# A change to a kernel

A Trainium2 kernel in raw Bass. Each change is traced through the code before it is run; then its result is given, and at the end why.

## The inputs

From the reference program:

~~~python
kernel_name = 'mk_lm_tower_d1_tok_ids1024_r4_1a19a5'
~~~

The reference program's inputs, by name, type and shape:

~~~text
x: int32 [32, 128]
mask_BS_i1_0: int32 [32, 128]
L0_tok_emb: float32 [28, 256]
L0_tok_pca_lookup: float32 [28, 20]
L0_tok_proj_w: float32 [20, 256]
L0_tok_proj_b: float32 [256]
L0_tok_fus_w: float32 [512, 256]
L0_tok_fus_b: float32 [256]
L0_tok_ln_g: float32 [256]
L0_tok_ln_b: float32 [256]
L0_attn_Wq: float32 [256, 16, 64]
L0_attn_bq: float32 [16, 64]
L0_attn_Wk: float32 [256, 16, 64]
L0_attn_bk: float32 [16, 64]
L0_attn_Wv: float32 [256, 16, 64]
L0_attn_bv: float32 [16, 64]
L0_attn_Wo: float32 [16, 64, 256]
L0_attn_bo: float32 [256]
L0_attn_gamma: float32 [256]
L0_attn_beta: float32 [256]
L0_ffn_wg: float32 [256, 16]
L0_ffn_bg: float32 [16]
L0_ffn_w1: float32 [16, 256, 64]
L0_ffn_b1: float32 [16, 64]
L0_ffn_w2: float32 [16, 64, 256]
L0_ffn_b2: float32 [16, 256]
L0_ffn_gamma: float32 [256]
L0_ffn_beta: float32 [256]
~~~

## The kernel

This version passes the check below. Parts that the changes do not touch are left out, as marked.

~~~python
from contextlib import ExitStack
import numpy as np
import concourse.bass as bass
from concourse import mybir
F32 = mybir.dt.float32
F16 = mybir.dt.float16
I32 = mybir.dt.int32
ALU = mybir.AluOpType
ACT = mybir.ActivationFunctionType
AX = mybir.AxisListType
P = 128
B, S, D = 32, 128, 256
V = 28
H, K = 16, 64
E, FP = 16, 64
KC = D // P
HD = H * K // P
NJ = E * FP // P
UD = 64
R2, ONE, SHIFT = 2 * V, 2 * V + 1, 2 * V + 2
GB = 4
NG = B // GB
TAKE = S // 2
T_SCALE = 16.0
G_SCALE = 16.0
Y_SCALE = 16.0
W_SCALE = 64.0
X_SCALE = 64.0
MASK_BIG = 32768.0
INPUTS = {
# ... lines 31 to 43 left out
    def __init__(self, pair, off):
        self.pair, self.off, self.par = pair, off, off % 2
    def plus(self, n):
        return At(self.pair, self.off + n)
    def val(self, times=1, add=0):
        return self.pair * (2 * times) + (times * self.off + add)
    def half(self, times=1, add=0):
        return self.pair * times + (times * (self.off // 2) + add)
    def from_(self, n):
        return not isinstance(self.pair, int) or 2 * self.pair + self.off >= n
def build(nc, d, out):
    with ExitStack() as ctx:
        def sb(name, shape, dt=F32, scope=ctx):
            return scope.enter_context(nc.sbuf_tensor("s_" + name, shape, dt))
        def sem(name):
            return ctx.enter_context(nc.semaphore(name))
# ... lines 60 to 65 left out
        w1s = sb("w1s", [P, 2, KC, E * FP], F16)
        w2s = sb("w2s", [P, 2, NJ, D], F16)
        wgs = sb("wgs", [P, 2, KC, E], F16)
        b1T = sb("b1T", [P, NJ])
        b2s = sb("b2s", [P, D], F16)
        expert_of = sb("expert_of", [P, NJ, P], F16)
        mhalf = sb("mhalf", [P, B])
        eps_y, eps_x, eps_z = (sb(n, [P, 1]) for n in ("eps_y", "eps_x", "eps_z"))
        gp = sb("gp", [P, 2, 4, 2, UD], F16)
        zh, zl = sb("zh", [P, HD, D], F16), sb("zl", [P, HD, D], F16)
        mr = sb("mr", [P, D], F16)
        ub = sb("ub", [P, B, 2, P], F16)
        uf = sb("uf", [P, B, UD])
        ones = sb("ones", [P, UD])
        psum = [ctx.enter_context(nc.psum_tensor(f"ps{n}", [P, 512], F32)) for n in range(8)]
        met = sem("met")
        def both(t):
            return t.rearrange("p a b -> p (a b)")
        one = ctx.enter_context(ExitStack())
        def sb1(name, shape, dt=F32):
            return sb(name, shape, dt, one)
# ... lines 87 to 116 left out
            sem(n) for n in ("in_tok", "in_tab", "in_row", "in_qkv", "in_qk_b", "in_wo", "in_w12", "in_lnb", "in_bo",
                             "in_b2"))
        zeroed = sem("zeroed")
        ids_ok, hot_ok, masked_ok = sem("ids_ok"), sem("hot_ok"), sem("masked_ok")
        cnt_ready, len_ok, shares_ok = sem("cnt_ready"), sem("len_ok"), sem("shares_ok")
        pp_ready, lhs_ok, tab_ready = sem("pp_ready"), sem("lhs_ok"), sem("tab_ready")
        tab_step, tts_ok = sem("tab_step"), sem("tts_ok")
        m_ok, mt_ready, mt_ok = sem("m_ok"), sem("mt_ready"), sem("mt_ok")
        mhi_ok = sem("mhi_ok")
        qkv_ready, qkv_ok, g_ready, ghi_ok, glo_ok, z_ready, zhi_ok, z_ok = (
            sem(n) for n in ("qkv_ready", "qkv_ok", "g_ready", "ghi_ok", "glo_ok", "z_ready", "zhi_ok", "z_ok"))
        w_hi = sem("w_hi")
        st_a, t_a, hi_a, lo_a, f_a, sq_a = (sem(n) for n in ("st_a", "t_a", "hi_a", "lo_a", "f_a", "sq_a"))
        var_ok, r1_ok = sem("var_ok"), sem("r1_ok")
        f_b, h_b, bn_b, ag_b, mv_b, tok_b = (sem(n) for n in ("f_b", "h_b", "bn_b", "ag_b", "mv_b", "tok_b"))
        v2_ok, r2_ok, r12_ok, u_ok = sem("v2_ok"), sem("r2_ok"), sem("r12_ok"), sem("u_ok")
        st_c, t_c, hi_c, lo_c = (sem(n) for n in ("st_c", "t_c", "hi_c", "lo_c"))
        stage_w = stage[:].rearrange("p a (c n) -> p a c n", c=KC)
        wo_v = stage[:, 3, :].rearrange("p (c n) -> p c n", c=HD)
        w1_v = stage2[:, 0, :].rearrange("p (c n) -> p c n", c=KC)
# ... lines 137 to 141 left out
        G_PARTS = [(hf, ab, m) for hf in range(2) for ab in range(2) for m in range(2)]
        Z_BANKS = [(0, 2), (1, 3), (4, 6), (5, 7)]
        def g_part(hf, ab, m):
            c = (4 * hf + 2 * ab) * UD
            return psum[m][0:UD, c:c + 2 * UD].rearrange("p (t u) -> p t u", t=2)
        with nc.Block() as block:
# ... lines 148 to 197 left out
                def stage_rows(g, done, sem_out):
                    if g.from_(2):
                        pool.wait_ge(done, g.val(1, -1))
                    for c in range(2):
                        nc.gpsimd.tensor_copy(stg[:, g.par, :, c, :], uf_g[:, g.val()]).then_inc(sem_out, 1)
# ... lines 203 to 212 left out
                def add_beta(b):
                    pool.wait_ge(h_b, b.val(1, 1))
                    nc.gpsimd.tensor_tensor(tok[:, b.val(), :], ht[:, b.par, :], be1_b[:], ALU.add).then_inc(tok_b, 1)
# ... lines 216 to 234 left out
                def hi_part(g, t_sem, out_sem):
                    act.wait_ge(t_sem, g.val(1, 1))
                    nc.scalar.activation(ub_g[:, g.val(), :, 0, :], psum[2 + g.par][:].rearrange("p (f t) -> p f t", f=GB),
                                         ACT.Copy).then_inc(out_sem, 1)
                def squares(b, bank):
                    act.wait_ge(f_a, b.val(1, 1))
                    if b.from_(1):
                        act.wait_ge(sq_a, b.val())
                    nc.scalar.activation(sq[:], psum[bank][:, 0:D], ACT.Square,
                                         accum_out=ssq[:, bass.ds(b.val(), 1)]).then_inc(sq_a, 1)
                def hi_and_squares(g, gb):
                    hi_part(g, t_a, hi_a)
                    for f in range(GB):
                        squares(At(gb, g.off * GB + f), 4 + f)
# ... lines 249 to 264 left out
            def _(dve):
                def bcast(t, n):
                    return t.rearrange("p (b o) -> p b o", o=1).to_broadcast([P, B, n])
# ... lines 268 to 279 left out
                for c in range(KC):
                    nc.vector.tensor_copy(lhs_t[:, KC + c, 0:V], proj_bT[:, c:c + 1].to_broadcast([P, V])).then_inc(lhs_ok, 1)
                    nc.vector.tensor_copy(lhs_t[:, KC + c, V:2 * V], psum[7][:, c * V:(c + 1) * V]).then_inc(lhs_ok, 1)
                dve.wait_ge(cnt_ready, 1)
                for n in range(2):
                    nc.vector.tensor_scalar(cnt_len[:, 16 * n:16 * n + 16].rearrange("p (b o) -> p b o", o=1),
                                            cnt_ps[n][:, :, V:V + 1], 1.0, None, ALU.max).then_inc(len_ok, 1)
                dve.wait_ge(len_ok, 2)
                nc.vector.reciprocal(share[:], cnt_len[:]).then_inc(len_ok, 1)
# ... lines 289 to 297 left out
                dve.wait_ge(tab_step, 1)
                nc.vector.tensor_scalar(msum[0:2 * V, 1:2], msum[0:2 * V, 0:1], -1.0 / D, None, ALU.mult).then_inc(tab_step, 1)
                dve.wait_ge(tab_step, 2)
                nc.vector.tensor_scalar(tt[0:2 * V, 0, :], tab, msum[0:2 * V, 1:2], None, ALU.add).then_inc(tab_step, 1)
                dve.wait_ge(tab_step, 3)
                dve.wait_ge(in_row, 48)
                nc.vector.tensor_tensor(tt[0:2 * V, 1, :], tt[0:2 * V, 0, :], g_b[0:2 * V, :], ALU.mult).then_inc(tab_step, 1)
                dve.wait_ge(tts_ok, 1)
                nc.vector.scalar_tensor_tensor(out=both(tts[UD:P]), in0=both(tt[:]), scalar=T_SCALE, in1=both(tts[0:UD]),
                                               op0=ALU.mult, op1=ALU.subtract).then_inc(tts_ok, 1)
                dve.wait_ge(in_lnb, 16)
                nc.vector.tensor_copy(mb[0:2 * V, :], tt[0:2 * V, 1, :]).then_inc(tab_step, 1)
                dve.wait_ge(tab_step, 5)
                nc.vector.reduce_sum(msum[:, 2:3], mb[:], AX.X).then_inc(tab_step, 1)
                dve.wait_ge(tab_step, 6)
                nc.vector.tensor_scalar(msum[:, 3:4], msum[:, 2:3], -1.0 / D, None, ALU.mult).then_inc(tab_step, 1)
                dve.wait_ge(tab_step, 7)
                nc.vector.tensor_scalar(mbo[:], mb[:], msum[:, 3:4], None, ALU.add).then_inc(m_ok, 1)
                def lo_part(g, hi_sem, out_sem):
                    dve.wait_ge(hi_sem, g.val(1, 1))
                    nc.vector.tensor_tensor(ub_g[:, g.val(), :, 1, :],
                                            psum[2 + g.par][:].rearrange("p (f t) -> p f t", f=GB),
                                            ub_g[:, g.val(), :, 0, :], ALU.subtract).then_inc(out_sem, 1)
                with dve.Fori(0, NG // 2) as k:
                    for g in range(2):
                        lo_part(At(k, g), hi_a, lo_a)
                dve.wait_ge(mt_ready, 1)
                nc.vector.tensor_copy(both(mt[:]), psum[7][:, 0:KC * UD]).then_inc(mt_ok, 1)
                dve.wait_ge(mhi_ok, 1)
                nc.vector.scalar_tensor_tensor(out=mr[UD:P, :], in0=mbo[:], scalar=Y_SCALE, in1=mr[0:UD, :],
                                               op0=ALU.mult, op1=ALU.subtract).then_inc(mhi_ok, 1)
                dve.wait_ge(in_qk_b, 48)
                for n in range(3):
                    dve.wait_ge(qkv_ready, n + 1)
                    src = psum[4 + n][:].rearrange("p (c u) -> p c u", c=HD)
                    nc.vector.tensor_copy(qkv_t[:, n], src).then_inc(qkv_ok, 1)
                    dve.wait_ge(qkv_ok, 2 * n + 1)
                    nc.vector.tensor_copy(qkv_t[:, n, :, ONE:ONE + 1], bT[:, n, :].rearrange("p (c o) -> p c o", o=1))\
                        .then_inc(qkv_ok, 1)
                dve.wait_ge(ghi_ok, len(G_PARTS))
                for hf, ab, m in G_PARTS:
                    nc.vector.scalar_tensor_tensor(out=gp[UD:P, hf, m::2, ab, :], in0=g_part(hf, ab, m),
                                                   scalar=G_SCALE * K ** -0.5, in1=gp[0:UD, hf, m::2, ab, :],
                                                   op0=ALU.mult, op1=ALU.subtract).then_inc(glo_ok, 1)
                for n in range(4):
                    dve.wait_ge(z_ready, n + 1)
                    zc = slice(Z_BANKS[n][0], Z_BANKS[n][1] + 1, 2)
                    zp = psum[4 + n % 3][:].rearrange("p (a n) -> p a n", a=2)
                    nc.vector.tensor_scalar(zh[:, zc, :], zp, Y_SCALE, None, ALU.mult).then_inc(zhi_ok, 1)
                    dve.wait_ge(zhi_ok, n + 1)
                    nc.vector.scalar_tensor_tensor(out=zl[:, zc, :], in0=zp, scalar=Y_SCALE, in1=zh[:, zc, :],
                                                   op0=ALU.mult, op1=ALU.subtract).then_inc(z_ok, 1)
                dve.wait_ge(in_w12, 48)
                dve.wait_ge(in_b2, 16 * 8)
                dve.wait_ge(zeroed, 8)
                parts = ((both(w1s[:, 0]), both(w1s[:, 1]), stage2[:, 0, :]), (both(w2s[:, 0]), both(w2s[:, 1]), stage2[:, 1, :]),
                         (both(wgs[:, 0]), both(wgs[:, 1]), both(wg_f[:])))
                for n, (hi, lo, src) in enumerate(parts):
                    nc.vector.tensor_scalar(hi, src, W_SCALE, None, ALU.mult).then_inc(w_hi, 1)
                for r in (32, 64):
                    nc.vector.tensor_scalar(b2s[r:r + E, :], b2_f[r:r + E, :], W_SCALE, None, ALU.mult).then_inc(w_hi, 1)
                for n, (hi, lo, src) in enumerate(parts):
                    dve.wait_ge(w_hi, n + 1)
                    nc.vector.scalar_tensor_tensor(out=lo, in0=src, scalar=W_SCALE, in1=hi, op0=ALU.mult,
                                                   op1=ALU.subtract).then_inc(w_hi, 1)
                dve.wait_ge(w_hi, 5)
                nc.vector.scalar_tensor_tensor(out=b2s[64:64 + E, :], in0=b2_f[64:64 + E, :], scalar=W_SCALE,
                                               in1=b2s[64:64 + E, :], op0=ALU.mult, op1=ALU.subtract).then_inc(w_hi, 1)
                dve.wait_ge(r1_ok, 1)
                def h_of(b):
                    dve.wait_ge(f_b, b.val(1, 1))
                    if b.from_(2):
                        dve.wait_ge(tok_b, b.val(1, -1))
                    nc.vector.scalar_tensor_tensor(out=ht[:, b.par, :], in0=psum[4 + b.off % 4][:, 0:D],
                                                   scalar=r1[:, bass.ds(b.val(), 1)], in1=b_b[:],
                                                   op0=ALU.mult, op1=ALU.add).then_inc(h_b, 1)
                def stats_of(b):
                    dve.wait_ge(h_b, b.val(1, 1))
                    nc.vector.bn_stats(bst[:, b.par, :], ht[:, b.par, :]).then_inc(bn_b, 1)
                    dve.wait_ge(met, 1)
                    dve.wait_ge(bn_b, b.val(1, 1))
                    nc.vector.bn_aggr(mvh[:, b.par, :], bst[:, b.par, :]).then_inc(ag_b, 1)
                    dve.wait_ge(ag_b, b.val(1, 1))
                    nc.vector.tensor_copy(vh[:, bass.ds(b.val(), 1)], mvh[:, b.par, 1:2]).then_inc(mv_b, 1)
# ... lines 382 to 400 left out
            def _(pe):
# ... lines 402 to 413 left out
                for c in range(2 * KC):
                    nc.tensor.matmul(psum[6][0:UD, 0:D], lhs_t[:, c, :], fus_w[:, c, :], start=(c == 0), stop=False)
                nc.tensor.matmul(psum[6][0:UD, 0:D], row1[:], fus_b[:], start=False, stop=True).then_inc(tab_ready, 1)
                def transposes(g, staged, hi_sem, lo_sem, done):
                    pe.wait_ge(staged, g.val(2, 2))
                    if g.from_(2):
                        pe.wait_ge(lo_sem, g.val(1, -1))
                    for f in range(GB):
                        tp = nc.tensor.transpose(psum[2 + g.par][:, f * P:(f + 1) * P],
                                                 stg[:, g.par, f, :, :].rearrange("p c u -> p (c u)"), ident[:])
                    tp.then_inc(done, 1)
                def table_rows(b, bank, col, done):
                    for part in range(2):
                        mm = nc.tensor.matmul(psum[bank][:, 0:D], ub[:, b.val(), part, :], tts[:, col, :],
                                              start=(part == 0), stop=(part == 1))
                    mm.then_inc(done, 1)
                def group_a(g):
                    transposes(g, st_a, hi_a, lo_a, t_a)
                def group_f(g, gb):
                    pe.wait_ge(lo_a, g.val(1, 1))
                    for f in range(GB):
                        b = At(gb, (g.off * GB) + f)
                        if g.from_(1):
                            pe.wait_ge(sq_a, b.val(1, 1 - GB))
                        table_rows(b, 4 + f, 0, f_a)
# ... lines 439 to 455 left out
                for n in range(3):
                    for c in range(HD):
                        for kc in range(KC):
                            mm = nc.tensor.matmul(psum[4 + n][:, c * UD:(c + 1) * UD], stage_w[:, n, kc, c * P:(c + 1) * P],
                                                  mt[:, kc, :], start=(kc == 0), stop=(kc == KC - 1))
                    mm.then_inc(qkv_ready, 1)
                pe.wait_ge(qkv_ok, 6)
                for h in range(H):
                    k0 = K * (h % 2)
                    mm = nc.tensor.matmul(psum[h % 2][0:UD, (h // 2) * UD:(h // 2 + 1) * UD], qkv_t[k0:k0 + K, 0, h // 2, :],
                                          qkv_t[k0:k0 + K, 1, h // 2, :], start=True, stop=True)
                    if h >= H - 2:
                        mm.then_inc(g_ready, 1)
                pe.wait_ge(in_wo, 16)
                for n, chunks in enumerate(Z_BANKS):
                    if n >= 3:
                        pe.wait_ge(z_ok, n - 2)
                    for m, p in enumerate(chunks):
                        for ab in range(2):
                            h = 8 * (p // 4) + 4 * ab + p % 4
                            k0 = K * (h % 2)
                            mm = nc.tensor.matmul(psum[4 + n % 3][ab * UD:(ab + 1) * UD, m * D:(m + 1) * D],
                                                  qkv_t[k0:k0 + K, 2, h // 2, :], wo_v[k0:k0 + K, h // 2, :],
                                                  start=True, stop=True)
                    mm.then_inc(z_ready, 1)
                pe.wait_ge(z_ok, 4)
                for b in range(GB):
                    table_rows(At(0, b), 4 + b, 1, f_b)
# ... lines 484 to 495 left out
        two = ctx.enter_context(ExitStack())
        def sb2(name, shape, dt=F32):
            return sb(name, shape, dt, two)
        uh, ul = sb2("uh", [P, B, UD], F16), sb2("ul", [P, B, UD], F16)
        qh, ql = sb2("qh", [P, 2, 2, 4, P], F16), sb2("ql", [P, 2, 2, 4, P], F16)
        pf = sb2("pf", [P, 4, 512])
        ph, pl = sb2("ph", [P, 2, H, P], F16), sb2("pl", [P, 2, H, P], F16)
        mx = sb2("mx", [P, 2, H])
        mrow = sb2("mrow", [H, 2, P], F16)
        rsum = sb2("rsum", [P, 2, 8])
        cn = sb2("cn", [P, 2, 4, P])
        cth, ctl = sb2("cth", [P, 2, HD, P], F16), sb2("ctl", [P, 2, HD, P], F16)
        bsy, mvy = sb2("bsy", [P, 2, 6]), sb2("mvy", [P, 2, 2])
        vy, ry = sb2("vy", [P, 2]), sb2("ry", [P, 2])
        ytmp = sb2("ytmp", [P, 2, D])
        bsx = sb2("bsx", [P, 2, 6])
        vx, rx, negm = sb2("vx", [P, 2]), sb2("rx", [P, 2]), sb2("negm", [P, 2])
        xc = sb2("xc", [P, 2, D])
        A, ST, CB, MISC, YB = psum[0:2], psum[2:4], psum[4:6], psum[6], psum[7]
        shift_in = [sem(f"shift_in{n}") for n in range(2)]
        uh_ok, ul_ok = sem("uh_ok"), sem("ul_ok")
        q_ready, sm_ready, st_ready, mt2_ready, pv_ready, t_ready, y_ready, xt_ready, lg_ready = (
            sem(n) for n in ("q_ready", "sm_ready", "st_ready", "mt2_ready", "pv_ready", "t_ready", "y_ready", "xt_ready",
                             "lg_ready"))
        qhi_done, exp_done, phi_done, chi_done, mrow_done, xhi_done = (
            sem(n) for n in ("qhi_done", "exp_done", "phi_done", "chi_done", "mrow_done", "xhi_done"))
        qlo_done, max_done, rs_done, cn_done, clo_done, bsy_done, ystat, y_read, h2_done, bsx_done, xstat, xlo_done, lg_done = (
            sem(n) for n in ("qlo_done", "max_done", "rs_done", "cn_done", "clo_done", "bsy_done", "ystat", "y_read", "h2_done",
                             "bsx_done", "xstat", "xlo_done", "lg_done"))
        plo_done, vy_done, ry_done, vx_done, rx_done, neg_done, x_done = (
            sem(n) for n in ("plo_done", "vy_done", "ry_done", "vx_done", "rx_done", "neg_done", "x_done"))
        def flat(t):
            return t.rearrange("p t q -> p (t q)")
        def has(b):
            return 0 <= b < B
        STEPS = range(-2, B + 3)
        with nc.Block() as block:
            @block.sync
            def _(sp):
                def shift_rows(b):
                    sp.wait_ge(mrow_done, b + 1)
                    for ab in range(2):
                        r = ab * UD + SHIFT
                        sp.dma_start(qh[r:r + 1, b % 2].rearrange("o f t q -> o (f t) q"),
                                     mrow[8 * ab:8 * ab + 8, b % 2, :]).then_inc(shift_in[b % 2], 16)
                for b in range(B):
                    shift_rows(b)
            @block.gpsimd
            def _(pool):
                nc.gpsimd.tensor_copy(uh[:], uf[:]).then_inc(uh_ok, 1)
                pool.wait_ge(uh_ok, 1)
                nc.gpsimd.tensor_tensor(ul[:], uf[:], uh[:], ALU.subtract).then_inc(ul_ok, 1)
                def probs_lo(b, j):
                    pool.wait_ge(phi_done, 4 * b + j + 1)
                    if b >= 2:
                        pool.wait_ge(pv_ready, 2 * (b - 2) + j // 2 + 1)
                    nc.gpsimd.tensor_tensor(flat(pl[:, b % 2, 4 * j:4 * j + 4, :]), pf[:, j, :],
                                            flat(ph[:, b % 2, 4 * j:4 * j + 4, :]), ALU.subtract).then_inc(plo_done, 1)
                def root_y(b):
                    p = b % 2
                    pool.wait_ge(ystat, b + 1)
                    nc.gpsimd.tensor_tensor(vy[:, p:p + 1], mvy[:, p, 1:2], eps_y[:], ALU.add).then_inc(vy_done, 1)
                    pool.wait_ge(vy_done, b + 1)
                    nc.gpsimd.tensor_tensor(ry[:, p:p + 1], vy[:, p:p + 1], mhalf[:, 0:1], ALU.pow).then_inc(ry_done, 1)
                def x_rows(b):
                    p = b % 2
                    pool.wait_ge(xstat, b + 1)
                    nc.gpsimd.tensor_tensor(vx[:, p:p + 1], mvx[:, b, 1:2], eps_x[:], ALU.add).then_inc(vx_done, 1)
                    nc.gpsimd.tensor_scalar(negm[:, p:p + 1], mvx[:, b, 0:1], -1.0, 0.0, ALU.mult, ALU.add).then_inc(neg_done, 1)
# ... lines 565 to 584 left out
            def _(act):
                nc.scalar.preload_act_table(ACT.Exp)
                def q_hi(b, hf):
                    act.wait_ge(q_ready, 2 * b + hf + 1)
                    if b >= 2:
                        act.wait_ge(st_ready, 2 * (b - 2) + hf + 1)
                    nc.scalar.activation(flat(qh[:, b % 2, hf]), A[hf][:], ACT.Copy, scale=1.0 / G_SCALE).then_inc(qhi_done, 1)
                def exps(b, j):
                    act.wait_ge(st_ready, 2 * b + j // 2 + 1)
                    if b >= 1:
                        act.wait_ge(plo_done, 4 * (b - 1) + j + 1)
                    nc.scalar.activation(pf[:, j, :], ST[j % 2][:], ACT.Exp).then_inc(exp_done, 1)
                def probs_hi(b, j):
                    act.wait_ge(exp_done, 4 * b + j + 1)
                    if b >= 2:
                        act.wait_ge(pv_ready, 2 * (b - 2) + j // 2 + 1)
                    nc.scalar.activation(flat(ph[:, b % 2, 4 * j:4 * j + 4, :]), pf[:, j, :], ACT.Copy).then_inc(phi_done, 1)
                def context_hi(b, hf):
                    act.wait_ge(t_ready, 2 * b + hf + 1)
                    if b >= 2:
                        act.wait_ge(y_ready, b - 1)
                    nc.scalar.activation(flat(cth[:, b % 2, 4 * hf:4 * hf + 4, :]), CB[hf][:], ACT.Copy).then_inc(chi_done, 1)
                def max_row(b):
                    act.wait_ge(mt2_ready, b + 1)
                    if b >= 2:
                        act.wait_ge(shift_in[b % 2], 32 * (b // 2))
                    nc.scalar.activation(mrow[:, b % 2, :], MISC[0:H, 0:P], ACT.Copy, scale=-1.0).then_inc(mrow_done, 1)
                def x_hi(b):
                    act.wait_ge(xt_ready, b + 1)
                    nc.scalar.activation(xt_all[:, b, 0].rearrange("p c t -> p (c t)"), MISC[:, 0:D], ACT.Copy)\
                        .then_inc(xhi_done, 1)
# ... lines 616 to 638 left out
            def _(dve):
                def q_lo(b, hf):
                    dve.wait_ge(qhi_done, 2 * b + hf + 1)
                    if b >= 2:
                        dve.wait_ge(st_ready, 2 * (b - 2) + hf + 1)
                    nc.vector.scalar_tensor_tensor(out=flat(ql[:, b % 2, hf]), in0=A[hf][:], scalar=1.0 / G_SCALE,
                                                   in1=flat(qh[:, b % 2, hf]), op0=ALU.mult, op1=ALU.subtract)\
                        .then_inc(qlo_done, 1)
                def maxima(b, hf):
                    for ab in range(2):
                        dve.wait_ge(sm_ready, 2 * b + hf + 1)
                        if b >= 2:
                            dve.wait_ge(mt2_ready, b - 1)
                        c = 8 * ab + 4 * hf
                        nc.vector.tensor_reduce(mx[:, b % 2, c:c + 4], A[ab][:].rearrange("p (h k) -> p h k", h=4), AX.X,
                                                ALU.max).then_inc(max_done, 1)
                def context(b, hf):
                    dve.wait_ge(pv_ready, 2 * b + hf + 1)
                    c = CB[hf][:].rearrange("p (h u) -> p h u", u=UD)
                    r = rsum[:, hf].rearrange("p (h o) -> p h o", o=1)
                    nc.vector.reciprocal(r, c[:, :, ONE:ONE + 1]).then_inc(rs_done, 1)
                    dve.wait_ge(rs_done, 2 * b + hf + 1)
                    if b >= 1:
                        dve.wait_ge(t_ready, 2 * (b - 1) + hf + 1)
                    nc.vector.tensor_tensor(cn[:, hf].rearrange("p t (a u) -> p (t a) u", u=UD), c,
                                            r.to_broadcast([P, 8, UD]), ALU.mult).then_inc(cn_done, 1)
                def context_lo(b, hf):
                    dve.wait_ge(chi_done, 2 * b + hf + 1)
                    if b >= 2:
                        dve.wait_ge(y_ready, b - 1)
                    nc.vector.tensor_tensor(flat(ctl[:, b % 2, 4 * hf:4 * hf + 4, :]), CB[hf][:],
                                            flat(cth[:, b % 2, 4 * hf:4 * hf + 4, :]), ALU.subtract).then_inc(clo_done, 1)
                def output_stats(b):
                    dve.wait_ge(y_ready, b + 1)
                    nc.vector.bn_stats(bsy[:, b % 2, :], YB[:, 0:D]).then_inc(bsy_done, 1)
                    dve.wait_ge(bsy_done, b + 1)
                    if b >= 2:
                        dve.wait_ge(h2_done, b - 1)
                    nc.vector.bn_aggr(mvy[:, b % 2, :], bsy[:, b % 2, :]).then_inc(ystat, 1)
                def y_scaled(b):
                    dve.wait_ge(ystat, b + 1)
                    nc.vector.scalar_tensor_tensor(out=ytmp[:, b % 2, :], in0=YB[:, 0:D], scalar=mvy[:, b % 2, 0:1],
                                                   in1=ga1_b[:], op0=ALU.subtract, op1=ALU.mult).then_inc(y_read, 1)
                def h2(b):
                    dve.wait_ge(y_read, b + 1)
                    dve.wait_ge(ry_done, b + 1)
                    nc.vector.scalar_tensor_tensor(out=tok[:, b, :], in0=ytmp[:, b % 2, :], scalar=ry[:, b % 2:b % 2 + 1],
                                                   in1=tok[:, b, :], op0=ALU.mult, op1=ALU.add).then_inc(h2_done, 1)
                def x_stats(b):
                    dve.wait_ge(h2_done, b + 1)
                    nc.vector.bn_stats(bsx[:, b % 2, :], tok[:, b, :]).then_inc(bsx_done, 1)
                    dve.wait_ge(bsx_done, b + 1)
                    nc.vector.bn_aggr(mvx[:, b, :], bsx[:, b % 2, :]).then_inc(xstat, 1)
                def x_lo(b):
                    dve.wait_ge(xhi_done, b + 1)
                    nc.vector.tensor_tensor(xt_all[:, b, 1].rearrange("p c t -> p (c t)"), MISC[:, 0:D],
                                            xt_all[:, b, 0].rearrange("p c t -> p (c t)"), ALU.subtract).then_inc(xlo_done, 1)
                def logits_out(b):
                    dve.wait_ge(lg_ready, b + 1)
                    nc.vector.tensor_scalar(lg[:, b, :], YB[:, D:D + E], 1.0 / W_SCALE, None, ALU.mult).then_inc(lg_done, 1)
                for i in STEPS:
                    if has(i + 1):
# ... lines 701 to 711 left out
                    if has(i - 1):
                        context(i - 1, 1)
                    if has(i - 2):
                        x_stats(i - 2)
                    if has(i + 1):
                        maxima(i + 1, 1)
                    if has(i - 3):
                        x_lo(i - 3)
                        logits_out(i - 3)
                    if has(i - 1):
                        context_lo(i - 1, 0)
                        context_lo(i - 1, 1)
                    if has(i + 2):
                        q_lo(i + 2, 0)
            @block.tensor
            def _(pe):
                def q_rows(b, hf):
                    if b >= 1:
                        pe.wait_ge(max_done, 4 * (b - 1) + 3 + hf)
                    for t in range(4):
                        for part in range(2):
                            mm = nc.tensor.matmul(A[hf][:, t * P:(t + 1) * P], gp[:, hf, t].rearrange("p a u -> p (a u)"),
                                                  ub[:, b, part, :], start=(part == 0), stop=(part == 1))
                    mm.then_inc(q_ready, 1)
                def score_rows(b, hf):
                    if hf == 0:
                        pe.wait_ge(qlo_done, 2 * b + 2)
                    else:
                        pe.wait_ge(max_done, 4 * b + 2)
                    for t in range(4):
                        for ab in range(2):
                            r = slice(ab * UD, ab * UD + UD)
                            mm = nc.tensor.matmul(A[ab][:, t * P:(t + 1) * P], qh[r, b % 2, hf, t, :], ub[r, b, 0, :],
                                                  start=True, stop=True)
                    mm.then_inc(sm_ready, 1)
                def score_cols(b, hf):
                    if hf == 0:
                        pe.wait_ge(shift_in[b % 2], 32 * (b // 2) + 32)
                    if b >= 1 or hf:
                        pe.wait_ge(exp_done, 4 * b + 2 * hf)
                    for n, (part, q) in enumerate(((0, qh), (0, ql), (1, qh))):
                        for ab in range(2):
                            r = slice(ab * UD, ab * UD + UD)
                            mm = nc.tensor.matmul(ST[ab][:], ub[r, b, part, :], flat(q[r, b % 2, hf]),
                                                  start=(n == 0), stop=(n == 2))
                    mm.then_inc(st_ready, 1)
                def values(b, hf):
                    if b == 0 and hf == 0:
                        pe.wait_ge(ul_ok, 1)
                    pe.wait_ge(plo_done, 4 * b + 2 * hf + 2)
                    if b >= 1:
                        pe.wait_ge(clo_done, 2 * (b - 1) + hf + 1)
                    for t in range(4):
                        for ab in range(2):
                            c = (2 * t + ab) * UD
                            h = 8 * hf + 4 * ab + t
                            for n, (p, u) in enumerate(((ph, uh), (ph, ul), (pl, uh))):
                                mm = nc.tensor.matmul(CB[hf][:, c:c + UD], p[:, b % 2, h, :], u[:, b, :],
                                                      start=(n == 0), stop=(n == 2))
                    mm.then_inc(pv_ready, 1)
                def turn(b, hf):
                    pe.wait_ge(cn_done, 2 * b + hf + 1)
                    for t in range(4):
                        tp = nc.tensor.transpose(CB[hf][:, t * P:(t + 1) * P], cn[:, hf, t, :], ident[:])
                    tp.then_inc(t_ready, 1)
                def output(b, hf):
                    pe.wait_ge(clo_done, 2 * b + hf + 1)
                    for p in range(4 * hf, 4 * hf + 4):
                        for c, zz in ((cth, zh), (cth, zl), (ctl, zh)):
                            nc.tensor.matmul(YB[:, 0:D], c[:, b % 2, p, :], zz[:, p, :], start=(p == 0 and c is cth and zz is zh),
                                             stop=False)
                def residual(b):
                    for part in range(2):
                        mm = nc.tensor.matmul(YB[:, 0:D], ub[:, b, part, :], mr[:], start=False, stop=(part == 1))
                    mm.then_inc(y_ready, 1)
                def x_cols(b):
                    pe.wait_ge(x_done, b + 1)
                    pe.wait_ge(mrow_done, min(b + 4, B))
                    if b >= 1:
                        pe.wait_ge(xlo_done, b)
                    for c in range(KC):
                        tp = nc.tensor.transpose(MISC[:, c * P:(c + 1) * P], xc[:, b % 2, c * P:(c + 1) * P], ident[:])
                    tp.then_inc(xt_ready, 1)
                def logits(b):
                    pe.wait_ge(xlo_done, b + 1)
                    pe.wait_ge(y_read, min(b + 2, B))
                    if b >= 1:
                        pe.wait_ge(lg_done, b)
                    n = 0
                    for c in range(KC):
                        for xp, wp in ((0, 0), (0, 1), (1, 0)):
                            mm = nc.tensor.matmul(YB[:, D:D + E], xt_all[:, b, xp, c, :], wgs[:, wp, c, :],
                                                  start=(n == 0), stop=(n == 5))
                            n += 1
                    mm.then_inc(lg_ready, 1)
                def maxima_cols(b):
                    pe.wait_ge(max_done, 4 * b + 4)
                    if b >= 1:
                        pe.wait_ge(mrow_done, b)
                    if b >= 4:
                        pe.wait_ge(xlo_done, b - 3)
                    nc.tensor.transpose(MISC[0:H, 0:P], mx[:, b % 2, :], ident[:]).then_inc(mt2_ready, 1)
                for i in STEPS:
                    if has(i + 1):
# ... lines 816 to 830 left out
                        turn(i - 1, 0)
                        turn(i - 1, 1)
                    if has(i + 1):
                        maxima_cols(i + 1)
                    if has(i + 2):
                        q_rows(i + 2, 0)
                    if has(i - 1):
                        if i >= 2:
                            pe.wait_ge(y_read, i - 1)
                        if i >= 4:
                            pe.wait_ge(lg_done, i - 3)
                        output(i - 1, 0)
                    if has(i + 2):
                        q_rows(i + 2, 1)
                    if has(i - 1):
                        output(i - 1, 1)
                        residual(i - 1)
        two.close()
        b2_rows = (32, 64)
        takes = sb("takes", [P, B, S], F16)
        three = ctx.enter_context(ExitStack())
        def sb3(name, shape, dt=F32):
            return sb(name, shape, dt, three)
# ... lines 854 to 857 left out
        NT = B * E // P
# ... lines 859 to 865 left out
        def per_seq(t):
            return t.rearrange("p (b o) -> p b o", o=1).to_broadcast([P, B, E])
        def per_expert(t):
            return t.rearrange("p (o e) -> p o e", o=1).to_broadcast([P, B, E])
        with nc.Block() as block:
            @block.sync
            def _(sp):
                sp.dma_start(countdown[:], d["countdown"]).then_inc(in_cd, 16)
                sp.wait_ge(chosen_ok, 2)
                sp.wait_ge(takes_zero, 1)
                for n in range(P // E):
                    rows = slice(n * E, (n + 1) * E)
                    sp.dma_start(takes[0:E, n::P // E, :], unchosen[rows]).then_inc(takes_in, 16)
                    sp.dma_start(takes[b2_rows[0]:b2_rows[0] + E, n::P // E, :], chosen[rows]).then_inc(takes_in, 16)
                sp.wait_ge(takes_in, 16 * 2 * P // E)
            @block.gpsimd
            def _(pool):
                nc.gpsimd.memset(takes[:], 0.0).then_inc(takes_zero, 1)
                pool.wait_ge(takes_zero, 1)
                pool.wait_ge(chosen_ok, 2)
                for n in range(P // E):
                    rows = slice(n * E, (n + 1) * E)
                    pool.dma_start(takes[b2_rows[1]:b2_rows[1] + E, n::P // E, :], chosen[rows]).then_inc(takes_in2, 16)
                pool.wait_ge(takes_in2, 16 * P // E)
            @block.scalar
            def _(act):
                act.wait_ge(gate, 3)
                nc.scalar.activation(both(ge[:]), both(gl[:]), ACT.Exp).then_inc(g_exp, 1)
# ... lines 894 to 896 left out
                def then(ins):
                    step[0] += 1
                    ins.then_inc(gate, 1)
                    dve.wait_ge(gate, step[0])
# ... lines 901 to 908 left out
                def first_best(src, pick, m, w):
                    then(nc.vector.tensor_reduce(gm[:, m, :], src, AX.X, ALU.max))
                    then(nc.vector.tensor_tensor(gw[:], src, per_seq(gm[:, m, :]), ALU.is_equal))
                    then(nc.vector.tensor_tensor(gw[:], gw[:], per_expert(countdown[:]), ALU.mult))
                    then(nc.vector.tensor_reduce(gm[:, w, :], gw[:], AX.X, ALU.max))
                    then(nc.vector.tensor_tensor(pick, gw[:], per_seq(gm[:, w, :]), ALU.is_equal))
# ... lines 915 to 943 left out
            def _(pe):
                pe.wait_ge(gate, gate_steps[0])
                for n in range(NT):
                    tp = nc.tensor.transpose(psum[0][:, n * P:(n + 1) * P],
                                             gr[:, n * (P // E):(n + 1) * (P // E), :].rearrange("p b e -> p (b e)"), ident[:])
                tp.then_inc(rt_ready, 1)
        three.close()
        NH = 4
# ... lines 952 to 963 left out
        HB, ZB = psum[0:NH], psum[4:6]
# ... lines 965 to 970 left out
        def groups(eng, step):
            step(At(0, 0), True, False)
            step(At(0, 1), True, True)
            with eng.Fori(0, NG // 2 - 1) as k:
                for off in (2, 3):
                    step(At(k, off), True, True)
            step(At(0, NG), False, True)
        def tile_of(g, t):
            return At(g.pair * GB, g.off * GB + t)
# ... lines 980 to 982 left out
                def load(g):
                    if g.from_(2):
                        sp.wait_ge(h_ready, g.val(NJ, -NJ))
                    sp.dma_start(xg[:, g.par].rearrange("p f a c t -> p (f a c t)"),
                                 xt_all[:].rearrange("p (g f) a c t -> p g (f a c t)", f=GB)[:, g.val()])\
                        .then_inc(xg_in[g.par], 16)
                def store(b):
                    sp.wait_ge(o_ok, b.val(1, 1))
                    sp.dma_start(out[b.val()], ot[:, b.par, :]).then_inc(out_st[b.par], 16)
                def step(g, now, res):
                    if now and g.from_(1) and not (isinstance(g.pair, int) and g.off + 1 >= NG):
                        load(g.plus(1))
                    if res:
                        for t in range(GB):
                            store(tile_of(g.plus(-1), t))
# ... lines 998 to 1013 left out
                def tile(b):
                    if b.from_(2):
                        pool.wait_ge(o_ok, b.val(1, -1))
                    nc.gpsimd.tensor_tensor(hb[:, b.par, :], tok[:, b.val(), :], be2_b[:], ALU.add).then_inc(hb_ok, 1)
                    pool.wait_ge(zstat, b.val(1, 1))
                    nc.gpsimd.tensor_tensor(vz[:, b.par:b.par + 1], mvz[:, b.par, 1:2], eps_z[:], ALU.add)\
                        .then_inc(vz_ok, 1)
                    pool.wait_ge(vz_ok, b.val(1, 1))
                    nc.gpsimd.tensor_tensor(rz[:, b.par:b.par + 1], vz[:, b.par:b.par + 1], mhalf[:, 0:1], ALU.pow)\
                        .then_inc(rz_ok, 1)
# ... lines 1024 to 1031 left out
                def step(g, now, res):
                    if not now:
                        return
                    for j in range(NJ):
                        bank = HB[j % NH]
                        act.wait_ge(h_ready, g.val(NJ, j + 1))
                        nc.scalar.activation(bank[:], bank[:], ACT.Gelu, bias=b1T[:, j:j + 1], scale=1.0 / W_SCALE)\
                            .then_inc(gelu_done, 1)
                        act.wait_ge(gelu_done, g.val(NJ, j + 1))
                        if g.from_(2) and j == 0:
                            act.wait_ge(z_ready4, g.val(GB, -GB))
                        nc.scalar.activation(hid[:, g.par, 0, j, :], bank[:], ACT.Copy).then_inc(ghi_done, 1)
# ... lines 1044 to 1050 left out
                def lo(g, j):
                    bank = HB[j % NH]
                    dve.wait_ge(ghi_done, g.val(NJ, j + 1))
                    nc.vector.tensor_tensor(hid[:, g.par, 1, j, :], bank[:], hid[:, g.par, 0, j, :], ALU.subtract)\
                        .then_inc(glo_done, 1)
                def x_part(b):
                    nc.vector.tensor_scalar(x64[:, b.par, :], tok[:, b.val(), :], mvx[:, b.val(), 0:1],
                                            rx_all[:, bass.ds(b.val(), 1)], ALU.subtract, ALU.mult).then_inc(x64_ok, 1)
                def stats(b):
                    dve.wait_ge(z_ready4, b.val(1, 1))
                    dve.wait_ge(x64_ok, b.val(1, 1))
                    nc.vector.tensor_tensor(zt[:, b.par, :], ZB[b.par][:, 0:D], x64[:, b.par, :], ALU.add).then_inc(zt_ok, 1)
                    dve.wait_ge(zt_ok, b.val(1, 1))
                    nc.vector.bn_stats(bsz[:, b.par, :], zt[:, b.par, :]).then_inc(bsz_ok, 1)
                    dve.wait_ge(met, 1)
                    dve.wait_ge(bsz_ok, b.val(1, 1))
                    nc.vector.bn_aggr(mvz[:, b.par, :], bsz[:, b.par, :]).then_inc(zstat, 1)
                def finish(b):
                    dve.wait_ge(zstat, b.val(1, 1))
                    nc.vector.scalar_tensor_tensor(out=zs[:, b.par, :], in0=zt[:, b.par, :], scalar=mvz[:, b.par, 0:1],
                                                   in1=ga2_b[:], op0=ALU.subtract, op1=ALU.mult).then_inc(zs_ok, 1)
                    dve.wait_ge(zs_ok, b.val(1, 1))
                    dve.wait_ge(rz_ok, b.val(1, 1))
                    dve.wait_ge(hb_ok, b.val(1, 1))
                    if b.from_(2):
                        dve.wait_ge(out_st[b.par], b.half(16))
                    nc.vector.scalar_tensor_tensor(out=ot[:, b.par, :], in0=zs[:, b.par, :], scalar=rz[:, b.par:b.par + 1],
                                                   in1=hb[:, b.par, :], op0=ALU.mult, op1=ALU.add).then_inc(o_ok, 1)
                def step(g, now, res):
                    for j in range(NJ):
                        if now:
                            lo(g, j)
                        if res and j % 2 == 0:
                            x_part(tile_of(g.plus(-1), j // 2))
                        if res and j % 2 == 1:
                            b = tile_of(g.plus(-1), j // 2)
                            stats(b)
                            if b.from_(1):
                                finish(b.plus(-1))
# ... lines 1090 to 1108 left out
                def experts_out(b, g, t):
                    if t == 0:
                        pe.wait_ge(glo_done, g.val(NJ, NJ))
                    if b.from_(2):
                        pe.wait_ge(zt_ok, b.val(1, -1))
                    nc.tensor.matmul(ZB[b.par][:, 0:D], takes[:, b.val(), :], b2s[:], start=True, stop=False)
                    for j in range(NJ):
                        for hp, wp in ((0, 0), (0, 1), (1, 0)):
                            mm = nc.tensor.matmul(ZB[b.par][:, 0:D], hid[:, g.par, hp, j, t * P:(t + 1) * P], w2s[:, wp, j, :],
                                                  start=False, stop=(j == NJ - 1 and hp == 1))
                    mm.then_inc(z_ready4, 1)
                def step(g, now, res):
                    for j in range(NJ):
                        if now:
                            hidden(g, j)
                        if res and j % 2 == 1:
                            experts_out(tile_of(g.plus(-1), j // 2), g.plus(-1), j // 2)
                groups(pe, step)
def program(nc, aps, out):
    build(nc, aps, out)
def kernel(x, mask_BS_i1_0, L0_tok_emb, L0_tok_pca_lookup, L0_tok_proj_w, L0_tok_proj_b, L0_tok_fus_w, L0_tok_fus_b,
# ... lines 1130 to 1134 left out
    def lay(a):
        return np.ascontiguousarray(a)
    def chunks(a, n):
        return lay(np.asarray(a).reshape(n, P, -1).transpose(1, 0, 2))
    def column(a, n):
        return lay(np.asarray(a).reshape(n, P).T)
    def row(a):
        return lay(np.asarray(a).reshape(1, -1))
# ... lines 1143 to 1160 left out
    arrays["iota"] = np.tile(np.arange(V, dtype=np.float32), (P, 1))
    arrays["countdown"] = np.tile(np.arange(E, 0, -1, dtype=np.float32), (P, 1))
# ... lines 1163 to 1169 left out
    for name, (shape, dt) in INPUTS.items():
        arrays["in_" + name] = arrays.pop(name)
        aps[name] = nc.dram_tensor("in_" + name, shape, dt, kind="ExternalInput").ap()
    out = nc.dram_tensor("out", [B, S, D], F32, kind="ExternalOutput").ap()
# ... lines 1174 to 1177 left out
~~~

## The check

Each version is built for the chip and then run in the instruction-level simulator with its race detector on. The run must end, and the outputs must be finite and agree with the reference within bounds. A version can fail by a data race, a semaphore race, a deadlock, NaN or inf, wrong values, a read of memory that it has not written, or a refusal by the build. The simulator fills memory that was never written with NaN and refuses most reads of bytes that still belong to an earlier tile.

## Change 1, to the kernel above

~~~diff
--- before.py
+++ after.py
@@ -72,7 +72,7 @@
         mhalf = sb("mhalf", [P, B])
         eps_y, eps_x, eps_z = (sb(n, [P, 1]) for n in ("eps_y", "eps_x", "eps_z"))
         gp = sb("gp", [P, 2, 4, 2, UD], F16)
-        zh, zl = sb("zh", [P, HD, D], F16), sb("zl", [P, HD, D], F16)
+        z = sb("z", [P, HD, D])
         mr = sb("mr", [P, D], F16)
         ub = sb("ub", [P, B, 2, P], F16)
         uf = sb("uf", [P, B, UD])
@@ -123,8 +123,8 @@
         tab_step, tts_ok = sem("tab_step"), sem("tts_ok")
         m_ok, mt_ready, mt_ok = sem("m_ok"), sem("mt_ready"), sem("mt_ok")
         mhi_ok = sem("mhi_ok")
-        qkv_ready, qkv_ok, g_ready, ghi_ok, glo_ok, z_ready, zhi_ok, z_ok = (
-            sem(n) for n in ("qkv_ready", "qkv_ok", "g_ready", "ghi_ok", "glo_ok", "z_ready", "zhi_ok", "z_ok"))
+        qkv_ready, qkv_ok, g_ready, ghi_ok, glo_ok, z_ready, z_ok = (
+            sem(n) for n in ("qkv_ready", "qkv_ok", "g_ready", "ghi_ok", "glo_ok", "z_ready", "z_ok"))
         w_hi = sem("w_hi")
         st_a, t_a, hi_a, lo_a, f_a, sq_a = (sem(n) for n in ("st_a", "t_a", "hi_a", "lo_a", "f_a", "sq_a"))
         var_ok, r1_ok = sem("var_ok"), sem("r1_ok")
@@ -341,12 +341,9 @@
                                                    op0=ALU.mult, op1=ALU.subtract).then_inc(glo_ok, 1)
                 for n in range(4):
                     dve.wait_ge(z_ready, n + 1)
-                    zc = slice(Z_BANKS[n][0], Z_BANKS[n][1] + 1, 2)
-                    zp = psum[4 + n % 3][:].rearrange("p (a n) -> p a n", a=2)
-                    nc.vector.tensor_scalar(zh[:, zc, :], zp, Y_SCALE, None, ALU.mult).then_inc(zhi_ok, 1)
-                    dve.wait_ge(zhi_ok, n + 1)
-                    nc.vector.scalar_tensor_tensor(out=zl[:, zc, :], in0=zp, scalar=Y_SCALE, in1=zh[:, zc, :],
-                                                   op0=ALU.mult, op1=ALU.subtract).then_inc(z_ok, 1)
+                    nc.vector.tensor_scalar(z[:, Z_BANKS[n][0]:Z_BANKS[n][1] + 1:2, :],
+                                            psum[4 + n % 3][:].rearrange("p (a n) -> p a n", a=2),
+                                            Y_SCALE, None, ALU.mult).then_inc(z_ok, 1)
                 dve.wait_ge(in_w12, 48)
                 dve.wait_ge(in_b2, 16 * 8)
                 dve.wait_ge(zeroed, 8)
@@ -504,7 +501,7 @@
         mrow = sb2("mrow", [H, 2, P], F16)
         rsum = sb2("rsum", [P, 2, 8])
         cn = sb2("cn", [P, 2, 4, P])
-        cth, ctl = sb2("cth", [P, 2, HD, P], F16), sb2("ctl", [P, 2, HD, P], F16)
+        ctx_t = sb2("ctx_t", [P, 2, HD, P])
         bsy, mvy = sb2("bsy", [P, 2, 6]), sb2("mvy", [P, 2, 2])
         vy, ry = sb2("vy", [P, 2]), sb2("ry", [P, 2])
         ytmp = sb2("ytmp", [P, 2, D])
@@ -519,8 +516,8 @@
                              "lg_ready"))
         qhi_done, exp_done, phi_done, chi_done, mrow_done, xhi_done = (
             sem(n) for n in ("qhi_done", "exp_done", "phi_done", "chi_done", "mrow_done", "xhi_done"))
-        qlo_done, max_done, rs_done, cn_done, clo_done, bsy_done, ystat, y_read, h2_done, bsx_done, xstat, xlo_done, lg_done = (
-            sem(n) for n in ("qlo_done", "max_done", "rs_done", "cn_done", "clo_done", "bsy_done", "ystat", "y_read", "h2_done",
+        qlo_done, max_done, rs_done, cn_done, bsy_done, ystat, y_read, h2_done, bsx_done, xstat, xlo_done, lg_done = (
+            sem(n) for n in ("qlo_done", "max_done", "rs_done", "cn_done", "bsy_done", "ystat", "y_read", "h2_done",
                              "bsx_done", "xstat", "xlo_done", "lg_done"))
         plo_done, vy_done, ry_done, vx_done, rx_done, neg_done, x_done = (
             sem(n) for n in ("plo_done", "vy_done", "ry_done", "vx_done", "rx_done", "neg_done", "x_done"))
@@ -603,7 +600,7 @@
                     act.wait_ge(t_ready, 2 * b + hf + 1)
                     if b >= 2:
                         act.wait_ge(y_ready, b - 1)
-                    nc.scalar.activation(flat(cth[:, b % 2, 4 * hf:4 * hf + 4, :]), CB[hf][:], ACT.Copy).then_inc(chi_done, 1)
+                    nc.scalar.activation(flat(ctx_t[:, b % 2, 4 * hf:4 * hf + 4, :]), CB[hf][:], ACT.Copy).then_inc(chi_done, 1)
                 def max_row(b):
                     act.wait_ge(mt2_ready, b + 1)
                     if b >= 2:
@@ -662,12 +659,6 @@
                         dve.wait_ge(t_ready, 2 * (b - 1) + hf + 1)
                     nc.vector.tensor_tensor(cn[:, hf].rearrange("p t (a u) -> p (t a) u", u=UD), c,
                                             r.to_broadcast([P, 8, UD]), ALU.mult).then_inc(cn_done, 1)
-                def context_lo(b, hf):
-                    dve.wait_ge(chi_done, 2 * b + hf + 1)
-                    if b >= 2:
-                        dve.wait_ge(y_ready, b - 1)
-                    nc.vector.tensor_tensor(flat(ctl[:, b % 2, 4 * hf:4 * hf + 4, :]), CB[hf][:],
-                                            flat(cth[:, b % 2, 4 * hf:4 * hf + 4, :]), ALU.subtract).then_inc(clo_done, 1)
                 def output_stats(b):
                     dve.wait_ge(y_ready, b + 1)
                     nc.vector.bn_stats(bsy[:, b % 2, :], YB[:, 0:D]).then_inc(bsy_done, 1)
@@ -718,9 +709,6 @@
                     if has(i - 3):
                         x_lo(i - 3)
                         logits_out(i - 3)
-                    if has(i - 1):
-                        context_lo(i - 1, 0)
-                        context_lo(i - 1, 1)
                     if has(i + 2):
                         q_lo(i + 2, 0)
             @block.tensor
@@ -760,7 +748,7 @@
                         pe.wait_ge(ul_ok, 1)
                     pe.wait_ge(plo_done, 4 * b + 2 * hf + 2)
                     if b >= 1:
-                        pe.wait_ge(clo_done, 2 * (b - 1) + hf + 1)
+                        pe.wait_ge(chi_done, 2 * (b - 1) + hf + 1)
                     for t in range(4):
                         for ab in range(2):
                             c = (2 * t + ab) * UD
@@ -775,11 +763,9 @@
                         tp = nc.tensor.transpose(CB[hf][:, t * P:(t + 1) * P], cn[:, hf, t, :], ident[:])
                     tp.then_inc(t_ready, 1)
                 def output(b, hf):
-                    pe.wait_ge(clo_done, 2 * b + hf + 1)
+                    pe.wait_ge(chi_done, 2 * b + hf + 1)
                     for p in range(4 * hf, 4 * hf + 4):
-                        for c, zz in ((cth, zh), (cth, zl), (ctl, zh)):
-                            nc.tensor.matmul(YB[:, 0:D], c[:, b % 2, p, :], zz[:, p, :], start=(p == 0 and c is cth and zz is zh),
-                                             stop=False)
+                        nc.tensor.matmul(YB[:, 0:D], ctx_t[:, b % 2, p, :], z[:, p, :], start=(p == 0), stop=False)
                 def residual(b):
                     for part in range(2):
                         mm = nc.tensor.matmul(YB[:, 0:D], ub[:, b, part, :], mr[:], start=False, stop=(part == 1))
~~~

### Trace

1. The hunks, in order.
 - `zh, zl` (F16, `[P, HD, D]` each) become `z` in F32.
 - `zhi_ok` leaves the semaphore list.
 - The four-trip Z loop on VectorE becomes one `tensor_scalar` from `psum[4 + n % 3]` into `z`, incrementing `z_ok`.
 - `cth, ctl` (F16) become `ctx_t` in F32, `[P, 2, HD, P]`.
 - `clo_done` leaves the semaphore list.
 - `context_hi` writes `ctx_t` instead of `cth`.
 - `context_lo` and its two calls at DVE step i go, with their waits on `chi_done` and `y_ready`.
 - `values` waits `chi_done` instead of `clo_done` before writing `CB[hf]`.
 - `output` waits `chi_done` and issues one F32 matmul per p in place of three F16 ones, into `YB[:, 0:D]`.

2. Space. HD = 16·64/128 = 8. `z` takes 8·256·4 = 8192 bytes per partition; `zh` and `zl` took 2·8·256·2 = 8192. `ctx_t` takes 2·8·128·4 = 8192; `cth` and `ctl` took 2·2·8·128·2 = 8192. Growth is zero.

3. The Z loop. For n = 0 the slice is `z[:, 0:3:2, :]`, chunks 0 and 2; n = 1 gives 1 and 3; n = 2 gives 4 and 6; n = 3 gives 5 and 7. All eight chunks are written. PE reuses bank 4 at n = 3 after `pe.wait_ge(z_ok, n - 2)`, value 1, which the n = 0 read increments when it completes. `pe.wait_ge(z_ok, 4)` precedes the `table_rows` that overwrite banks 4 to 7. The dropped `zhi_ok` wait guarded only the read of `zh`, which no longer exists. The output is 4-byte and in SBUF, with one PSUM input, so it is legal. Semaphore count: one increment per n, total 4, as before.

4. Values. `zh + zl` approximated Y_SCALE·zp and `cth + ctl` approximated the turned context, so `ctx_t` times `z` keeps the same scale, with no rounding to F16. `residual` adds `ub` times `mr`, where `mr` also carries Y_SCALE. `start=(p == 0)`: for hf = 0, p runs 0..3 and only the first starts; hf = 1 runs 4..7 without a start; `residual` stops. One group, one start.

5. Operand rules for the new matmul: both operands are F32, stationary 128 columns, moving 256 columns, output 1 KiB inside one bank. The group then receives F16 matmuls from `residual`. PSUM accumulates in fp32 whatever the input type, and each individual matmul has matching operand types. Nothing printed forbids this.

6. `CB[hf]`. Does `chi_done` cover all readers before `values(b, hf)` overwrites? Readers for b-1 are the two VectorE instructions of `context` and the ScalarE copy of `context_hi`. The copy waits `t_ready`, the transposes wait `cn_done`, and `cn_done` is raised by the VectorE read. So `chi_done` ≥ 2(b-1)+hf+1 covers both. For b = 5, hf = 1 the value is 10, the count after `context_hi(4, 1)`. The same chain covers `rsum[:, hf]`, which `reciprocal` rewrites after `pv_ready`.

7. `ctx_t` reuse. `context_hi(b)` with b ≥ 2 waits `y_ready` ≥ b-1, raised by the residual of b-2, after the last matmul reading that slot. PE matmuls complete in program order, so the slot is free. `output(b, hf)` reads after `chi_done` 2b+hf+1; last trip 2·31+2 = 64, and 64 copies exist.

8. What else did the removed `clo_done` wait order? On DVE at step i the printed tail is `x_lo(i - 3)`, `logits_out(i - 3)`, then `context_lo(i - 1, 0)`. VectorE is a strict FIFO, and `clo_done` from `context_lo(i-1, 0)` was raised after `logits_out(i-3)`. PE's `output(i - 1, 0)` waited for it. So before the change, `output(i-1)` could write `YB` only after `logits_out(i-3)` had read `YB[:, D:D + E]`, in the same bank 7.

9. Is that order still given? The explicit wait is `if i >= 4: pe.wait_ge(lg_done, i - 3)`. At i = 10 that is `lg_done` ≥ 7, which is `logits_out(6)`. `logits_out(7)` is the DVE read of step 10 and raises `lg_done` to 8. At i = 3 there is no `lg_done` wait at all while `logits_out(0)` belongs to DVE step 3.

10. Could `logits(i-3)` on PE come after `output(i-1)`? Its call is in left-out lines. The printed tail from `turn(i - 1, 0)` to `residual(i - 1)` has no call, so it sits earlier in its step. With STEPS ending at i = 34, `logits_out(31)` needs a `logits(31)` no later than PE step 34. Its wait `y_read` ≥ min(b+2, B) equals i-1 for b = i-3, fitting that placement. Running it one step earlier would need `x_lo(i-2)`, a DVE step i+1 instruction behind `maxima` that PE has yet to feed. Thus `logits(i-3)` is in PE step i, ahead of `output(i-1, 0)`.

11. Does another chain reach `logits_out(i-3)`? After `logits(i-3)` PE waits on `cn_done` for i-1 (DVE `context`, earlier than `logits_out`), `max_done` 4(i+1)+4 (`maxima(i+1, 1)`, earlier), `mrow_done` i+1 (`max_row(i)` on ScalarE, earlier), `xlo_done` i-2 (`x_lo(i-3)`, the instruction just before), and `y_read` i-1 (needed by `logits(i-3)` itself, hence earlier). Then `chi_done` comes from ScalarE, whose printed helpers wait on `t_ready`, `y_ready` and similar. After `logits_out(i-3)` DVE step i has only `q_lo(i+2, 0)`, whose `qlo_done` is consumed by `score_rows(i+2, 0)` in a later step. No printed path closes it.

12. Do disjoint columns excuse it? Columns 0..255 against 256..271 do not share bytes, but they share bank 7 and all quadrants. The Trainium skill's PSUM page says a TensorE write and a VectorE read of one bank and quadrant at once raise a collision even at disjoint columns, so the guard must be by bank. The kernel itself orders `logits` against `y_read` on disjoint columns. In time the read is short and PE does eight transposes and eight matmuls in between, so an overlap-only detector could miss it.

13. Weighing. Space, arithmetic, buffer reuse, `CB` and counts are sound. The one fault found is the lost order between `logits_out(i-3)` and `output(i-1, 0)` on bank 7, first at i = 3. Being unordered, it is expected to be reported as a race or bank conflict, if the detector judges by ordering within a bank; otherwise the version would pass.

Verdict before the run: it fails with a data race (chance of passing: 44 in 100).

### Result

The version failed with a data race.

~~~text
PsumBankConflict: PSUM bank conflict (core 0): PE WRITE(ps7) and the earlier DVE READ(ps7) both use PSUM bank 7, partitions 0-31, and nothing orders them: the earlier instruction is DVE instruction #256 and engine PE is only synchronized with DVE instructions through #255.
Prior Instruction I-3504 : DVE TensorScalarPtr wait:S[lg_ready]>=1 out=[dt.float32@s_lg_set:[[512, 128], [1, 16]]] in=[dt.float32@ps7_set+256:[[512, 128], [1, 16]], 0.015625] op0=AluOpType.mult reverse0=False op1=AluOpType.bypass reverse1=False apply_transpose=False is_tensor_scalar_addr=False is_scalar_tensor_tensor=False is_tensor_tensor_scan=False negate_second_output=False  update:S[lg_done]++1
Current Instruction I-5312 :  PE Matmult wait:S[chi_done]>=5 out=[dt.float32@ps7_set:[[512, 128], [1, 256]]] in=[dt.float32@s_z_set:[[2048, 128], [1, 256]], dt.float32@s_ctx_t_set:[[2048, 128], [1, 128]]] start_tensor_calc=True stop_tensor_calc=False tile_size=(128, 128) tile_position=(0, 0) 
~~~

## Trying a fix

Steps 8 to 11 found this. The prior read, DVE #256 with `lg_ready` >= 1, is `logits_out(0)`. The PE write into `ps7` with `chi_done` >= 5 is `output(2, 0)` at i = 3. DVE is known only through #255. The repair waits for `lg_done` >= i - 2 from i = 3.

~~~diff
--- before.py
+++ after.py
@@ -824,6 +824,6 @@
                         if i >= 2:
                             pe.wait_ge(y_read, i - 1)
-                        if i >= 4:
-                            pe.wait_ge(lg_done, i - 3)
+                        if i >= 3:
+                            pe.wait_ge(lg_done, i - 2)
                         output(i - 1, 0)
                     if has(i + 2):
~~~

The wait now counts `logits_out(i - 3)`: 1 at i = 3 and 30 at i = 32, of 32 increments. The old `clo_done` chain implied the same order, since `context_lo` followed `logits_out` on VectorE, so a new deadlock is unlikely if `logits(i - 3)` is, as is likely, earlier in the PE step. SBUF totals do not move. What remains is a later fault hidden by this one, such as another lost order or a wrong value. Chance of passing: 89 in 100.

The patched version passed the check.

The run confirms that `lg_done` >= `i - 2` from i = 3 orders the pair, with no deadlock and values within bounds; the patched version was not run on a chip. It cures the fault and keeps the whole change. It gives up the overlap of `output(i - 1, 0)` with `logits_out(i - 3)`, which the passing kernel did not have either. The forecast's place for `logits(i - 3)` was a guess at left-out lines, marked likely.

## Why change 1 failed

Two engines' accesses to one PSUM bank and quadrant must be ordered, disjoint columns included; the rule is in the message and on the Trainium skill's PSUM page alike. Before the change, `output` waited on `clo_done`, raised by `context_lo(i - 1, 0)` behind `logits_out(i - 3)` in VectorE's queue, and so the bank was guarded too. If the two accesses overlap on a chip, that page says a collision error and wrong read data follow; that overlap is not run.

The trace in hindsight. Steps 8 to 11 decided it and hold. The message settles the closing doubt of steps 12 and 13: the checker judges by ordering within a bank. Step 12 miscounts: between `logits(i - 3)` and `output(i - 1, 0)` the printed lines make nine transposes, four in each `turn` and one in `maxima_cols(i + 1)`, not eight, but the verdict does not rest on that count. Step 10 placed `logits` in left-out PE lines by inference, and step 11 had left-out ScalarE and VectorE lines behind it. The messages print none of these lines, but the missing order bears out step 11, and the patched version passed with the wait that this placement allows.

To carry over. When a stage on one engine is removed and its consumer waits on another engine instead, list the earlier instructions of the removed stage's queue that the old wait also covered, and check PSUM neighbours by bank and quadrant rather than by column.
